# A change to a kernel

A Trainium2 kernel in raw Bass. Each change is traced through the code before it is run; then its result is given, and at the end why.

## The inputs

The reference program's inputs, by name, type and shape:

~~~text
L0_attn_x: float32 [2, 1024, 128]
L0_attn_Wq: float32 [128, 128]
L0_attn_Wk: float32 [128, 128]
L0_attn_Wv: float32 [128, 128]
L0_attn_Wbeta: float32 [128, 32]
L0_attn_bbeta: float32 [32]
L0_attn_Wo: float32 [128, 128]
L0_attn_bo: float32 [128]
L0_attn_ln_gamma: float32 [128]
L0_attn_ln_beta: float32 [128]
L0_ffn_router_w: float32 [8, 128]
L0_ffn_w1: float32 [8, 128, 512]
L0_ffn_w2: float32 [8, 512, 128]
L0_c: float32 [2, 128]
L0_wmod: float32 [128, 768]
~~~

## The kernel

This version passes the check below. Parts that the changes do not touch are left out, as marked.

~~~python
import numpy as np
import concourse.bass as bass
from concourse import mybir
from contextlib import ExitStack
F32 = mybir.dt.float32
BF16 = mybir.dt.bfloat16
U32 = mybir.dt.uint32
ALU = mybir.AluOpType
ACT = mybir.ActivationFunctionType
AX = mybir.AxisListType
P = 128
B, S, DM = 2, 1024, 128
H, DH, C = 16, 8, 2
HC = H * C
ROPE_HALF = DH // 2
NE, FF = 8, 512
TOPK = 2
NTOK = B * S
PAIRS = NTOK * TOPK
CAP = int(1.25 * PAIRS / NE) + 1
LN_EPS = 1e-5
DEN_EPS = 1e-6
TG = 4
GPB = S // (TG * P)
GROUPS = B * GPB
BLK = 32
BPT = P // BLK
SUB = 8
NSUB = BLK // SUB
HG = 4
NHG = H // HG
E1 = DH + 1
HALF = H // 2
SW = HALF * E1
HP = BLK // (C * DH)
PW = HP * E1
NB = TG * BPT
GT = TG * P
RW = DM + 2
CM = CAP - 1
CT = CM // P
ARENA = 24064
ROWS = 12 * 512
NHALF = [(0, 321), (321, 320)]
FT = FF // P
_widths = [("ident", P), ("gk", NSUB * P), ("own", P), ("cq", P), ("ck", P), ("kbias", NSUB),
           ("qmask", NSUB), ("causal", BLK), ("hmask", HG), ("smask", SW), ("tri", P), ("spread", P), ("tile_half", TG * 2 * BPT), ("blk", BPT),
           ("cos", GROUPS * TG * ROPE_HALF), ("sin", GROUPS * TG * ROPE_HALF), ("keep", GROUPS), ("iota", NE), ("pid", TG * TOPK)]
COL, _at = {}, 0
for _n, _w in _widths:
    COL[_n] = slice(_at, _at + _w)
    _at += _w
NCONST = _at
WALL = 3 * DM + HC
ROWV = 3 * DM + HC
def constants():
# ... lines 57 to 81 left out
    tab = lambda f: np.tile(f(ang).astype(np.float32).reshape(S // P, P, ROPE_HALF).transpose(1, 0, 2).reshape(P, -1), (1, B))
    c[:, COL["cos"]] = tab(np.cos)
    c[:, COL["sin"]] = tab(np.sin)
    c[:, COL["keep"]] = (np.arange(GROUPS) % GPB != 0)[None, :]
    c[:, COL["iota"]] = np.arange(NE)[None, :]
    tok = np.arange(TG)[None, :, None] * P + p[:, None, None]
    c[:, COL["pid"]] = (TOPK * tok + np.arange(TOPK)[None, None, :]).reshape(P, -1)
    return c
ROW_PARTS = (range(0, NHALF[1][0] // P), range(NHALF[1][0] // P, CT))
OUT_ORDER = list(range(GROUPS))
POOL_OUT = OUT_ORDER[1::4]
VECTOR_OUT = [g for g in OUT_ORDER if g not in POOL_OUT]
class Event:
    def __init__(self, sem, per, ahead):
        self.sem, self.per, self.ahead = sem, per, per if ahead else 0
    def now(self, step, k=None):
        return step * self.per + (self.ahead + (self.per if k is None else k))
    def before(self, step, k=None):
        assert self.ahead
        return step * self.per + (self.per if k is None else k)
class Part:
    def __init__(self, g, step, lo, hi, banks):
        self.g, self.step, self.lo, self.hi = g, step, lo, hi
        self.n = hi - lo
        self.tiles = range(lo, hi)
        self.T_y, self.T_o, self.T_n, self.T_l, self.T_h = banks
        self.stats = 2 * (2 * lo + 1) if lo else 0
def program(nc, x_d, wall_d, wo_d, rows_d, rwt_d, w1_d, w2_d, ct_d, wmod_d, const_d, bo_d, out_d):
    x_v = x_d.rearrange("b (g t p) c -> (b g) p t c", t=TG, p=P)
    out_v = out_d.rearrange("b (g t p) c -> (b g) p t c", t=TG, p=P)
    disp_d = nc.dram_tensor("dispatched", [ROWS, RW], F32, kind="Internal").ap()
    pair_d = nc.dram_tensor("pair_out", [PAIRS, DM], F32, kind="Internal").ap()
    pair_v = pair_d.rearrange("(g t p k) c -> g p t (k c)", t=TG, p=P, k=TOPK)
    def w1_v(e):
        return w1_d[bass.ds(e, 1), :, :].rearrange("e p f -> p (e f)")
    def w2_v(e):
        return w2_d[bass.ds(e, 1), :, :].rearrange("e (f p) h -> p (e f) h", p=P)
    ctx = ExitStack()
    with ctx:
        def sb(name, shape, dt=F32):
            return ctx.enter_context(nc.sbuf_tensor(name, shape, dt))
        def sem(name):
            return ctx.enter_context(nc.semaphore(name))
        ahead_of = {"dve": [], "act": [], "pe": [], "pool": [], "sp": []}
        def event(name, per, ahead=None):
            e = Event(sem(name), per, ahead)
            if ahead:
                ahead_of[ahead].append(e)
            return e
        const = sb("const", [P, NCONST])
        K = {n: const[:, s] for n, s in COL.items()}
# ... lines 133 to 156 left out
        def carver():
            at = [0]
            def carve(*shape):
                n = int(np.prod(shape))
                v = arena[:, at[0]:at[0] + n]
                at[0] += n
                assert at[0] <= ARENA
                names = "abcd"[:len(shape)]
                return v.rearrange(f"p ({' '.join(names)}) -> p {' '.join(names)}", **dict(zip(names, shape)))
            return carve
        carve = carver()
        X = sb("X", [P, GROUPS, TG * DM])
# ... lines 169 to 237 left out
        w0 = sb("w0", [P, TG])
        carve = carver()
        w1t = sb("w1t", [P, 2, FF])
        w2t = sb("w2t", [P, 2, FT, DM])
        xb = carve(2, CT, RW)
        lastx = sb("lastx", [NE, RW])
        lastT = sb("lastT", [P, NE + 1])
        lastO = sb("lastO", [P, NE])
        lastR = sb("lastR", [NE, DM])
        bT = carve(2, CAP)
        hid = carve(2, FT, CAP)
        oT = carve(2, CAP)
        meta = sb("meta", [P, 2, CT, 2])
        orow = carve(2, CT, DM)
        yb = carve(GROUPS, TG, TOPK, DM)
        ys = carve(GROUPS, TG, DM)
        yo = carve(GROUPS, TG, DM)
        ps = ctx.enter_context(nc.psum_tensor("ps", [P, 8, 512], F32))
# ... lines 256 to 265 left out
        s_ms = sem("memsets")
# ... lines 267 to 362 left out
        w2_in = [event(f"w2_in{u}", 16) for u in range(2)]
        xb_in = [event(f"xb_in{u}", 16) for u in range(2)]
        s_lastx, s_lastT, s_lastT_sb = sem("last_in"), sem("last_T"), sem("last_T_sb")
        bT_ps = [event(f"slots_T_ps{u}", 1) for u in range(2)]
        bT_done = [event(f"slots_T{u}", 3, "dve") for u in range(2)]
        meta_done = [event(f"slot_meta{u}", 1) for u in range(2)]
        up_ps = [event(f"up_ps{u}", 2 * FT, "pe") for u in range(2)]
        hid_done = [event(f"hidden{u}", 2 * FT, "act") for u in range(2)]
        dn_ps = [event(f"down_ps{u}", 2, "pe") for u in range(2)]
        oT_done = [event(f"down_T{u}", 3, "dve") for u in range(2)]
        r_ps = [event(f"rows_ps{u}", 2, "pe") for u in range(2)]
        r_done = [event(f"rows_done{u}", CT, "dve") for u in range(2)]
        osc = [event(f"rows_out{u}", 16 * CT) for u in range(2)]
        outs_left = [event(f"outs_left{u}", 1, "sp") for u in range(2)]
        s_lastO, s_lastR, s_lastS = sem("last_out_T"), sem("last_out_rows"), sem("last_rows_out")
        s_yb = [sem(f"pairs_in{g}") for g in range(GROUPS)]
        s_ys, s_yg, s_yo = sem("pairs_sum"), sem("pairs_gated"), sem("out_ready")
        s_pys, s_pyg, s_pyo = sem("pool_pairs_sum"), sem("pool_pairs_gated"), sem("pool_out_ready")
        s_out = sem("out_written")
        def made(n, a):
            return 2 * (n - 1) + a + 1
        def whole(g):
            return Part(g, g, 0, TG, (T6, T7, T4, T4, T5))
        half_a = Part(GROUPS - 1, GROUPS - 1, 0, TG // 2, (T4, T5, T4, T4, T5))
        half_b = Part(GROUPS - 1, GROUPS, TG // 2, TG, (T6, T7, T6, T6, T7))
        def rope_table(name, g):
            v = K[name].rearrange("p (g t d) -> p g t d", g=GROUPS, t=TG)[:, bass.ds(g, 1), :, :]
            return v.rearrange("p g t d -> p (g t) d").unsqueeze(2).to_broadcast([P, TG, 2 * H, ROPE_HALF])
        def output_gate(g):
            return gate_b[:].rearrange("p b g c -> p (b g) c")[:, g:g + 1, :].to_broadcast([P, TG, DM])
        block = ctx.enter_context(nc.Block())
        def apart(eng):
            eng.sem_inc(s_apart, 1)
        def start_ahead(eng, who):
            for e in ahead_of[who]:
                eng.sem_inc(e.sem, e.ahead)
        @block.sync
        def _(sp):
# ... lines 401 to 412 left out
            for u in range(2):
                sp.dma_start(w1t[:, u, :], w1_v(u)).then_inc(w1_in[u].sem, 16)
                sp.dma_start(w2t[:, u], w2_v(u)).then_inc(w2_in[u].sem, 16)
            sp.wait_ge(s_fillms, 3)
            for n in range(12):
# ... lines 418 to 425 left out
            def slots(e):
                return disp_d[bass.ds(e * CAP, CM), :].rearrange("(p a) c -> p (a c)", a=CT)
            sp.dma_start(xb[:, 0, :, :].rearrange("p a c -> p (a c)"), slots(0)).then_inc(xb_in[0].sem, 16)
            sp.dma_start(lastx[:], disp_d[0:NE * CAP, :].rearrange("(e s) c -> e s c", s=CAP)[:, CM, :]).then_inc(s_lastx, 16)
            sp.dma_start(xb[:, 1, :, :].rearrange("p a c -> p (a c)"), slots(1)).then_inc(xb_in[1].sem, 16)
            def next_slots(u, i):
                sp.wait_ge(bT_ps[u].sem, bT_ps[u].now(i))
                sp.wait_ge(meta_done[u].sem, meta_done[u].now(i))
                sp.dma_start(xb[:, u, :, :].rearrange("p a c -> p (a c)"), slots(i * 2 + (u + 2))).then_inc(xb_in[u].sem, 16)
            def outs_gone(u, i):
                sp.wait_ge(osc[u].sem, osc[u].now(i))
                sp.sem_inc(outs_left[u].sem, 1)
            with sp.Fori(0, NE // 2 - 1) as i:
                next_slots(0, i)
                sp.wait_ge(up_ps[0].sem, up_ps[0].now(i))
                sp.dma_start(w1t[:, 0, :], w1_v(i * 2 + 2)).then_inc(w1_in[0].sem, 16)
                next_slots(1, i)
                sp.wait_ge(dn_ps[0].sem, dn_ps[0].now(i))
                sp.dma_start(w2t[:, 0], w2_v(i * 2 + 2)).then_inc(w2_in[0].sem, 16)
                sp.wait_ge(up_ps[1].sem, up_ps[1].now(i))
                sp.dma_start(w1t[:, 1, :], w1_v(i * 2 + 3)).then_inc(w1_in[1].sem, 16)
                outs_gone(0, i)
                sp.wait_ge(dn_ps[1].sem, dn_ps[1].now(i))
                sp.dma_start(w2t[:, 1], w2_v(i * 2 + 3)).then_inc(w2_in[1].sem, 16)
                outs_gone(1, i)
            next_slots(0, NE // 2 - 1)
            outs_gone(0, NE // 2 - 1)
            for u in range(2):
                sp.wait_ge(osc[u].sem, osc[u].now(NE // 2 - 1))
# ... lines 455 to 463 left out
            sp.wait_ge(s_out, 16 * GROUPS)
        @block.gpsimd
        def _(pool):
            g_ = nc.gpsimd
            g_.memset(half_neg[:], -0.5).then_inc(s_ms, 1)
            g_.memset(ones_row[:], 1.0).then_inc(s_ms, 1)
            g_.memset(ones_b[:], 1.0).then_inc(s_ms, 1)
            start_ahead(pool, "pool")
            pool.wait_ge(s_ms, 3)
            def inv_std(p, n):
                pool.wait_ge(stats_b.sem, stats_b.now(p.g, p.stats + (n + 1) * (2 * p.n + 1)))
                g_.tensor_tensor(rstd[:, 0, p.lo:p.hi], ve[:, 0, p.lo:p.hi], half_neg[:, 0, p.lo:p.hi], ALU.pow).then_inc(rstd_done.sem, 1)
            def gated_rows(p):
                pool.wait_ge(row_done.sem, row_done.now(p.step, 1))
                g_.tensor_tensor(gh[:, p.lo:p.hi], row[:, p.lo:p.hi, 0, 0:DM], group_table(gate_b, p.g, p.n), ALU.mult).then_inc(gh_done.sem, 1)
            def dispatch(p):
                pool.wait_ge(s_filled, 16 * 16)
# ... lines 481 to 489 left out
            def group_table(v, g, tiles=TG):
                return v[:].rearrange("p b g c -> p (b g) c")[:, bass.ds(g, 1), :].to_broadcast([P, tiles, DM])
            def rows_of(v, g):
                return v[:, bass.ds(g, 1), :].rearrange("p g (t c) -> p (g t) c", c=DM)
            def rope_products(g):
                pool.wait_ge(raw_done.sem, raw_done.now(g))
                uv = raw[:, :, 0:2 * DM].rearrange("p t (h r d) -> p t h r d", r=2, d=ROPE_HALF)
                g_.tensor_tensor(m3[:], uv[:, :, :, 0, :], rope_table("sin", g), ALU.mult).then_inc(rope_b.sem, 1)
                g_.tensor_tensor(m4[:], uv[:, :, :, 1, :], rope_table("cos", g), ALU.mult).then_inc(rope_b.sem, 1)
            def residual_bias(g):
                pool.wait_ge(n1_done.sem, n1_done.now(g))
                pool.wait_ge(s_tables, 3)
                x_ = rows_of(X, g)
                g_.tensor_tensor(x_, x_, group_table(attn_b, g), ALU.add).then_inc(xb_done.sem, 1)
            def query_factors(g):
                pool.wait_ge(ex_done.sem, ex_done.now(g))
                g_.tensor_tensor(fq[:], ex[:, 0:TG * HC].unsqueeze(2).to_broadcast([P, TG * HC, NSUB]),
                                 K["qmask"].unsqueeze(1).to_broadcast([P, TG * HC, NSUB]), ALU.mult).then_inc(fq_done.sem, 1)
            def keys_decayed(g):
                pool.wait_ge(phi_done.sem, phi_done.now(g))
                for t in range(TG):
                    f = ex[:, (2 * TG + t) * HC:(2 * TG + t + 1) * HC].rearrange("p (h c) -> p h c", c=C)
                    g_.tensor_tensor(ks[:, t], phi[:, t, H:2 * H, :].unsqueeze(2).to_broadcast([P, H, C, DH]),
                                     f.unsqueeze(3).to_broadcast([P, H, C, DH]), ALU.mult).then_inc(ks_done.sem, 1)
            def mask_scores(g, t):
                pool.wait_ge(s_copied.sem, s_copied.now(g, t + 1))
                if t >= 2:
                    pool.wait_ge(w_done.sem, w_done.now(g, t - 1))
                else:
                    pool.wait_ge(w_done.sem, w_done.before(g, TG - 1 + t))
                g_.tensor_tensor(s_mk[:, t % 2], s_sb[:, t % 2].rearrange("p a (h t) -> p (a h) t", t=BLK),
                                 K["causal"].unsqueeze(1).to_broadcast([P, H, BLK]), ALU.mult).then_inc(s_masked.sem, 1)
# ... lines 522 to 562 left out
            for n, at in enumerate((slice(1, 2), slice(2, GROUPS + 1))):
                pool.wait_ge(stats_a.sem, stats_a.now(0 if n == 0 else GROUPS - 1))
                g_.tensor_tensor(rstd[:, at], ve[:, at], half_neg[:, at], ALU.pow).then_inc(s_rstd, 1)
            pool.wait_ge(s_const, 16)
            rope_products(0)
# ... lines 568 to 573 left out
            with pool.Fori(0, GROUPS - 1) as g:
                pool_body(g, True)
            pool_body(GROUPS - 1, False)
            with pool.Fori(0, NE // 2) as i:
                for u in range(2):
                    for a in range(CT):
                        if a in (r.start for r in ROW_PARTS):
                            pool.wait_ge(r_done[u].sem, r_done[u].now(i, ROW_PARTS[a > 0].stop))
                            apart(pool)
                        pool.indirect_dma_start(pair_d, bass.IndirectOffsetOnAxis(ap=meta[:, u, a, 0:1].bitcast(U32), axis=0),
                                                orow[:, u, a, :], None, bounds_check=PAIRS - 1, oob_is_err=False).then_inc(osc[u].sem, 16)
            pool.wait_ge(s_lastR, 2)
            pool.indirect_dma_start(pair_d, bass.IndirectOffsetOnAxis(ap=lastx[:, DM:DM + 1].bitcast(U32), axis=0),
                                    lastR[:], None, bounds_check=PAIRS - 1, oob_is_err=False).then_inc(s_lastS, 16)
            for n, g in enumerate(POOL_OUT):
                pool.wait_ge(s_yb[g], 16)
                g_.tensor_tensor(ys[:, g], yb[:, g, :, 0, :], yb[:, g, :, 1, :], ALU.add).then_inc(s_pys, 1)
                pool.wait_ge(s_pys, n + 1)
                g_.tensor_tensor(ys[:, g], ys[:, g], output_gate(g), ALU.mult).then_inc(s_pyg, 1)
                pool.wait_ge(s_pyg, n + 1)
                g_.tensor_tensor(yo[:, g].rearrange("p t c -> p (t c)"), ys[:, g].rearrange("p t c -> p (t c)"), X[:, g], ALU.add).then_inc(s_pyo, 1)
        @block.scalar
        def _(act):
# ... lines 597 to 601 left out
            def layer_input(g):
                act.wait_ge(n1T.sem, n1T.now(g))
                act.wait_ge(s_modc_sb, 3)
                a_.activation(hT[:], T4, ACT.Identity, bias=modc[:, 0, bass.ds(g, 1)], scale=modc[:, 1, bass.ds(g, 1)]).then_inc(hT_done.sem, 1)
            def projections(g):
                for t in range(TG):
                    act.wait_ge(proj.sem, proj.now(g, t + 1))
                    a_.copy(raw[:, t, :], ps[:, 5 - t % 2, 0:WALL]).then_inc(raw_done.sem, 1)
            def softplus(g):
                act.wait_ge(zclamp.sem, zclamp.now(g))
                a_.activation(ze[:], zl[:], ACT.Exp, scale=-1.0).then_inc(zexp.sem, 1)
                act.wait_ge(zexp.sem, zexp.now(g))
                a_.activation(zn[:], ze[:], ACT.Ln, bias=1.0).then_inc(zln.sem, 1)
            def factors(g):
                act.wait_ge(expo_ps.sem, expo_ps.now(g))
                for i in range(NSUB):
                    f = a_.activation(fk[:].rearrange("p t h i -> p (t h) i")[:, :, i], T5[:, i * TG * HC:(i + 1) * TG * HC],
                                      ACT.Exp, bias=K["kbias"][:, i:i + 1])
                f.then_inc(fk_done.sem, 1)
                a_.activation(ex[:], T4[:, 0:3 * TG * HC + TG * 2 * BPT], ACT.Exp, scale=-1.0).then_inc(ex_done.sem, 1)
            def feature_exp(g):
                act.wait_ge(rmin_done.sem, rmin_done.now(g))
                a_.activation(rexp[:], rmin[:], ACT.Exp).then_inc(rexp_done.sem, 1)
            def query_factors_T(g):
                act.wait_ge(tfq.sem, tfq.now(g))
                for j in range(HG):
                    f = a_.mul(fqx[:, :, :, j, :].rearrange("p t b s -> p (t b) s"),
                               T5.rearrange("p (n s) -> p n s", s=BLK), K["hmask"][:, j:j + 1])
                f.then_inc(fqx_done.sem, 1)
            def keys_T(g):
                act.wait_ge(tk.sem, tk.now(g))
                a_.copy(kT[:], T4).then_inc(kT_done.sem, 1)
            def values(g):
                act.wait_ge(s_dms, 1)
                act.wait_ge(raw_done.sem, raw_done.now(g))
                a_.copy(v1[:, :, :, 0:DH], raw[:, :, 2 * DM:3 * DM].rearrange("p t (h d) -> p t h d", d=DH)).then_inc(v1_done.sem, 1)
                act.wait_ge(v1_done.sem, v1_done.now(g))
                for j in range(BPT):
                    a_.mul(vx[:, :, j, :], v1[:].rearrange("p t h e -> p t (h e)"), K["blk"][:, j:j + 1]).then_inc(vx_done.sem, 1)
            def queries_T(g):
                for a, bank in enumerate((T4, T5)):
                    act.wait_ge(tqi.sem, tqi.now(g, a + 1))
                    a_.copy(qiT[:, a, :], bank).then_inc(qiT_done.sem, 1)
            def copy_scores(g, t):
                act.wait_ge(sd_group.sem, sd_group.now(g, NHG * (t + 1)))
                if t >= 2:
                    act.wait_ge(s_masked.sem, s_masked.now(g, t - 1))
                else:
                    act.wait_ge(s_masked.sem, s_masked.before(g, TG - 1 + t))
                a_.copy(s_sb[:, t % 2], S_ps).then_inc(s_copied.sem, 1)
            def output_T(p):
                act.wait_ge(yT_ps.sem, yT_ps.now(p.step))
                a_.copy(yT[:, p.lo * P:p.hi * P], p.T_y[:, p.lo * P:p.hi * P]).then_inc(yT_done.sem, 1)
            def second_input(p):
                act.wait_ge(n2T.sem, n2T.now(p.step))
                at = bass.ds(p.g, 1)
                a_.activation(h2T[:, p.lo * P:p.hi * P], p.T_n[:, p.lo * P:p.hi * P], ACT.Identity, bias=modc[:, 2, at], scale=modc[:, 3, at]).then_inc(h2T_done.sem, 1)
            def pair_rows(p):
                act.wait_ge(h2_ps.sem, h2_ps.now(p.step))
                act.wait_ge(rows_left.sem, rows_left.before(p.g))
                for k in range(TOPK):
                    a_.copy(row[:, p.lo:p.hi, k, 0:DM], p.T_h.rearrange("p (t c) -> p t c", c=DM)[:, p.lo:p.hi]).then_inc(row_done.sem, 1)
            def gap(p):
                act.wait_ge(dl_done.sem, dl_done.now(p.step))
                a_.activation(de[:, p.lo:p.hi], dl[:, p.lo:p.hi], ACT.Exp).then_inc(de_done.sem, 1)
# ... lines 667 to 720 left out
            with act.Fori(0, NE // 2) as i:
                for u in range(2):
                    for f in range(FT):
                        for n, (c0, cn) in enumerate(NHALF):
                            k = 2 * f + n
                            act.wait_ge(up_ps[u].sem, up_ps[u].now(i, k + 1))
                            if k == 0:
                                act.wait_ge(dn_ps[u].sem, dn_ps[u].before(i))
                            a_.activation(hid[:, u, f, c0:c0 + cn], ps[:, k % 4, 0:cn], ACT.Silu).then_inc(hid_done[u].sem, 1)
        @block.vector
        def _(dve):
            v_ = nc.vector
            v_.memset(fill[:], 0.0).then_inc(s_fillms, 1)
            v_.memset(zero[:], 0.0).then_inc(s_fillms, 1)
# ... lines 735 to 740 left out
            v_.memset(state[:, 0], 0.0).then_inc(s_state0, 1)
            def layernorm(src, at, done, first, lo=0, hi=TG, ready=None):
                for t in range(lo, hi):
                    if ready:
                        dve.wait_ge(*ready(t))
                    v_.bn_stats(st6[:, at, t, :], src[:, t, :]).then_inc(done, 1)
                for t in range(lo, hi):
                    dve.wait_ge(done, first + (t - lo + 1))
                    apart(dve)
                    v_.bn_aggr(mv[:, at, t, :], st6[:, at, t, :]).then_inc(done, 1)
                dve.wait_ge(done, first + 2 * (hi - lo))
                v_.tensor_scalar(ve[:, at, lo:hi], mv[:, at, lo:hi, 1], LN_EPS, None, ALU.add).then_inc(done, 1)
            def rows_of(v, g):
                return v[:, bass.ds(g, 1), :].rearrange("p g (t c) -> p (g t) c", c=DM)
            def statistics(g):
                dve.wait_ge(s_x if g else s_x0, 16)
                layernorm(rows_of(X, g), g + 1, stats_a.sem, g * (2 * TG + 1))
            def normalised(g):
                dve.wait_ge(s_rstd, 1 if isinstance(g, int) else 2)
                at = bass.ds(g + 1, 1)
                for t in range(TG):
                    v_.tensor_scalar(n1[:, t, :], rows_of(X, g)[:, t, :], mv[:, at, t, 0:1].rearrange("p a o -> p (a o)"),
                                     rstd[:, at, t], ALU.subtract, ALU.mult).then_inc(n1_done.sem, 1)
            def decay_logits(g):
                dve.wait_ge(raw_done.sem, raw_done.now(g))
                v_.tensor_tensor(zn[:], raw[:, :, 3 * DM:WALL], vecs[:, 3 * DM:ROWV].unsqueeze(1).to_broadcast([P, TG, HC]), ALU.add).then_inc(zadd.sem, 1)
                dve.wait_ge(zadd.sem, zadd.now(g))
                v_.tensor_scalar(zl[:], zn[:], -30.0, None, ALU.max).then_inc(zclamp.sem, 1)
            def rope_products(g):
                uv = raw[:, :, 0:2 * DM].rearrange("p t (h r d) -> p t h r d", r=2, d=ROPE_HALF)
                v_.tensor_tensor(m1[:], uv[:, :, :, 0, :], rope_table("cos", g), ALU.mult).then_inc(rope_a.sem, 1)
                v_.tensor_tensor(m2[:], uv[:, :, :, 1, :], rope_table("sin", g), ALU.mult).then_inc(rope_a.sem, 1)
            def rates(g):
                dve.wait_ge(zln.sem, zln.now(g))
                v_.tensor_scalar(rate[:], zn[:], float(-np.log(0.999)), float(-np.log(0.001)), ALU.max, ALU.min).then_inc(rate_done.sem, 1)
                dve.wait_ge(rate_done.sem, rate_done.now(g))
            def block_rates(g):
                dve.wait_ge(sum_ps.sem, sum_ps.now(g))
                v_.tensor_tensor(sums[:], T4[:, 448:448 + BPT].unsqueeze(1).to_broadcast([P, TG * 2, BPT]),
                                 K["tile_half"].rearrange("p (a b) -> p a b", b=BPT), ALU.mult).then_inc(sums_done.sem, 1)
            def rotated(g):
                rv = rot[:].rearrange("p t h (r d) -> p t h r d", d=ROPE_HALF)
                dve.wait_ge(rope_a.sem, rope_a.now(g))
                v_.tensor_tensor(rv[:, :, :, 0, :], m1[:], m2[:], ALU.subtract).then_inc(rot_done.sem, 1)
                dve.wait_ge(rope_b.sem, rope_b.now(g))
                v_.tensor_tensor(rv[:, :, :, 1, :], m3[:], m4[:], ALU.add).then_inc(rot_done.sem, 1)
                dve.wait_ge(rot_done.sem, rot_done.now(g))
                v_.tensor_scalar(rmin[:], rot[:], 0.0, None, ALU.min).then_inc(rmin_done.sem, 1)
# ... lines 789 to 798 left out
            def queries_T(g):
                dve.wait_ge(tq.sem, tq.now(g))
                for j in range(HG):
                    f = v_.tensor_scalar(qx[:, :, :, j, :].rearrange("p t b s -> p (t b) s"),
                                         T4.rearrange("p (n s) -> p n s", s=BLK), K["hmask"][:, j:j + 1], None, ALU.mult)
                f.then_inc(qx_done.sem, 1)
            def factors_T(g):
                dve.wait_ge(tfk.sem, tfk.now(g))
                v_.tensor_copy(fkT[:], T5).then_inc(fkT_done.sem, 1)
            def kept_decays(g):
                dve.wait_ge(ex_done.sem, ex_done.now(g))
                v_.tensor_copy(dec[:], ex[:, 3 * TG * HC:3 * TG * HC + TG * 2 * BPT]).then_inc(dec_done.sem, 1)
# ... lines 811 to 828 left out
            def gated(g, t):
                dve.wait_ge(sd_group.sem, sd_group.now(g, NHG * (t + 1)))
                dve.wait_ge(s_masked.sem, s_masked.now(g, t + 1))
                if t >= 2:
                    dve.wait_ge(att_ps.sem, att_ps.now(g, t - 1))
                else:
                    dve.wait_ge(att_ps.sem, att_ps.before(g, TG - 1 + t))
                v_.tensor_tensor(wts[:, t % 2].rearrange("p (a h) t -> p a (h t)", a=2), s_mk[:, t % 2].rearrange("p (a h) t -> p a (h t)", a=2),
                                 D_ps, ALU.mult).then_inc(w_done.sem, 1)
            def normed(g, t):
                dve.wait_ge(att_ps.sem, att_ps.now(g, t + 1))
                ov_ = O_ps.rearrange("p (h e) -> p h e", e=E1)
                v_.tensor_scalar(den[:, t, :], ov_[:, :, DH], DEN_EPS, None, ALU.add).then_inc(den_done.sem, 1)
                dve.wait_ge(den_done.sem, den_done.now(g, t + 1))
                v_.reciprocal(rden[:, t, :], den[:, t, :]).then_inc(rden_done.sem, 1)
                dve.wait_ge(rden_done.sem, rden_done.now(g, t + 1))
                v_.tensor_tensor(y[:, t], ov_[:, :, 0:DH], rden[:, t, :].unsqueeze(2).to_broadcast([P, H, DH]), ALU.mult).then_inc(y_done.sem, 1)
# ... lines 846 to 856 left out
            def second_norm(p):
                layernorm(x2, 0, stats_b.sem, stats_b.now(p.g, p.stats + 2 * p.n + 1), p.lo, p.hi,
                          ready=lambda t: (x2_done.sem, x2_done.now(p.g, t + 1)))
                dve.wait_ge(rstd_done.sem, rstd_done.now(p.step, 2))
                for t in p.tiles:
                    v_.tensor_scalar(n2[:, t, :], x2[:, t, :], mv[:, 0, t, 0:1], rstd[:, 0, t:t + 1], ALU.subtract, ALU.mult).then_inc(n2_done.sem, 1)
# ... lines 863 to 913 left out
            def residual(p):
                dve.wait_ge(gh_done.sem, gh_done.now(p.step))
                x_ = rows_of(X, p.g)[:, p.lo:p.hi, :]
                v_.tensor_tensor(x_, x2[:, p.lo:p.hi, :], gh[:, p.lo:p.hi, :], ALU.add).then_inc(base_done.sem, 1)
# ... lines 918 to 1019 left out
            for n in range(2):
                v_.scalar_tensor_tensor(gates[:, :, n, :], gsign[:, :, n, :], -1.0, gabs[:, :, n, :], ALU.add, ALU.mult).then_inc(s_gate, 1)
            dve.wait_ge(s_gate, 7)
            dve.wait_ge(s_vecs, 1)
            def per_group(v):
                return v.unsqueeze(2).to_broadcast([P, B, GPB, DM])
# ... lines 1026 to 1032 left out
            def last_slots():
                v_.memset(lastT[:, NE:NE + 1], 0.0).then_inc(s_lastT_sb, 1)
                dve.wait_ge(s_lastT, 1)
                v_.tensor_copy(lastT[:, 0:NE], T4[:, 0:NE]).then_inc(s_lastT_sb, 1)
                dve.wait_ge(s_lastT_sb, 2)
            def slots_T(u, i, e):
                dve.wait_ge(bT_ps[u].sem, bT_ps[u].now(i))
                dve.wait_ge(up_ps[u].sem, up_ps[u].before(i))
                v_.tensor_copy(bT[:, u, 0:512], ps[:, 0, :]).then_inc(bT_done[u].sem, 1)
                v_.tensor_copy(bT[:, u, 512:CM], ps[:, 1, 0:P]).then_inc(bT_done[u].sem, 1)
                if isinstance(e, int):
                    last_slots()
                v_.tensor_copy(bT[:, u, CM:CAP], lastT[:, bass.ds(e, 1)] if not isinstance(e, int) else lastT[:, e:e + 1]).then_inc(bT_done[u].sem, 1)
            def slot_meta(u, i):
                dve.wait_ge(xb_in[u].sem, xb_in[u].now(i))
                dve.wait_ge(outs_left[u].sem, outs_left[u].before(i))
                v_.tensor_copy(meta[:, u], xb[:, u, :, DM:RW]).then_inc(meta_done[u].sem, 1)
            def down_T(u, i, only=None):
                for n, (c0, cn) in enumerate(NHALF):
                    if only in (None, n):
                        dve.wait_ge(dn_ps[u].sem, dn_ps[u].now(i, n + 1))
                        if n == 0:
                            dve.wait_ge(r_ps[u].sem, r_ps[u].before(i))
                        v_.tensor_copy(oT[:, u, c0:c0 + cn], ps[:, 4 + n, 0:cn]).then_inc(oT_done[u].sem, 1)
                if only != 0:
                    dve.wait_ge(oT_done[u].sem, oT_done[u].now(i, 2))
                    v_.tensor_copy(lastO[:, bass.ds(i * 2 + u, 1)], oT[:, u, CM:CAP]).then_inc(oT_done[u].sem, 1)
            def rows(u, i, part):
                dve.wait_ge(r_ps[u].sem, r_ps[u].now(i, part + 1))
                if part == 0:
                    dve.wait_ge(outs_left[u].sem, outs_left[u].before(i))
                for n, a in enumerate(ROW_PARTS[part]):
                    v_.tensor_scalar(orow[:, u, a, :], ps[:, 6 + part, n * P:(n + 1) * P], meta[:, u, a, 1:2], None, ALU.mult).then_inc(r_done[u].sem, 1)
            slots_T(0, 0, 0)
            slot_meta(0, 0)
            with dve.Fori(0, NE // 2) as i:
                slots_T(1, i, i * 2 + 1)
                down_T(0, i)
                slot_meta(1, i)
                rows(0, i, 0)
                rows(0, i, 1)
                down_T(1, i, 0)
                slots_T(0, i + 1, i * 2 + 2)
                rows(1, i, 0)
                down_T(1, i, 1)
                rows(1, i, 1)
                slot_meta(0, i + 1)
            dve.wait_ge(s_lastO, 1)
            v_.tensor_scalar(lastR[:], T4[0:NE, 0:P], lastx[:, DM + 1:RW], None, ALU.mult).then_inc(s_lastR, 2)
            for n, g in enumerate(VECTOR_OUT):
                dve.wait_ge(s_yb[g], 16)
                v_.tensor_tensor(ys[:, g], yb[:, g, :, 0, :], yb[:, g, :, 1, :], ALU.add).then_inc(s_ys, 1)
                dve.wait_ge(s_ys, n + 1)
                v_.tensor_tensor(ys[:, g], ys[:, g], output_gate(g), ALU.mult).then_inc(s_yg, 1)
                dve.wait_ge(s_yg, n + 1)
                v_.tensor_tensor(yo[:, g].rearrange("p t c -> p (t c)"), ys[:, g].rearrange("p t c -> p (t c)"), X[:, g], ALU.add).then_inc(s_yo, 1)
        @block.tensor
        def _(pe):
            mm = nc.tensor.matmul
            start_ahead(pe, "pe")
            pe.wait_ge(s_vec, 16)
            pe.wait_ge(s_ms, 3)
            mm(ps[:, 1, 0:ROWV], ones_row[:], vec_row[:], start=True, stop=True).then_inc(s_vecp, 1)
            pe.wait_ge(s_wmod, 16)
            pe.wait_ge(s_csilu, 1)
            for n, j in enumerate((0, 1, 3, 4)):
                f = mm(ps[:, 0, n * B:(n + 1) * B], wmod[:, j * DM:(j + 1) * DM], c_silu[:], start=True, stop=True)
            f.then_inc(s_modc, 1)
            pe.wait_ge(s_const, 16)
            pe.wait_ge(s_wall, 16)
            def tr(out, in_, **kw):
                return nc.tensor.transpose(out, in_, ident[0:in_.shape[0], 0:in_.shape[0]])
            def norm_T(g):
                pe.wait_ge(n1_done.sem, n1_done.now(g))
                for t in range(TG):
                    f = tr(T4[:, t * P:(t + 1) * P], n1[:, t, :])
                f.then_inc(n1T.sem, 1)
            def project(g):
                pe.wait_ge(hT_done.sem, hT_done.now(g))
                for t in range(TG):
                    if t >= 2:
                        pe.wait_ge(raw_done.sem, raw_done.now(g, t - 1))
                    mm(ps[:, 5 - t % 2, 0:WALL], hT[:, t * P:(t + 1) * P], wall[:], start=True, stop=True).then_inc(proj.sem, 1)
            def exponents(g):
                pe.wait_ge(raw_done.sem, raw_done.now(g))
                pe.wait_ge(rate_done.sem, rate_done.now(g))
                rv = rate[:].rearrange("p t h -> p (t h)")
                mm(T4[:, 448:448 + BPT], rv, K["blk"], start=True, stop=True).then_inc(sum_ps.sem, 1)
                for i in range(NSUB):
                    f = mm(T5[:, i * TG * HC:(i + 1) * TG * HC], K["gk"][:, i * P:(i + 1) * P], rv, start=True, stop=True)
# ... lines 1123 to 1126 left out
                mm(T4[:, 3 * TG * HC:3 * TG * HC + TG * 2 * BPT], K["spread"], sums[:].rearrange("p a b -> p (a b)"),
                   start=True, stop=True).then_inc(expo_ps.sem, 1)
            def query_T(g):
                pe.wait_ge(phi_done.sem, phi_done.now(g))
# ... lines 1131 to 1148 left out
            def decayed_query_T(g):
                pe.wait_ge(qi_done.sem, qi_done.now(g))
                pe.wait_ge(kT_done.sem, kT_done.now(g))
                pe.wait_ge(fkT_done.sem, fkT_done.now(g))
                for a in range(2):
                    for t in range(TG):
                        f = tr(ps[:, 4 + a, t * P:(t + 1) * P], qi[:, t, a * HALF:(a + 1) * HALF].rearrange("p h c d -> p (h c d)"))
                    f.then_inc(tqi.sem, 1)
# ... lines 1157 to 1203 left out
            def tile_ahead(g, t):
                adds(g, t)
                scores(g, t)
            def output_T(p):
                pe.wait_ge(y_done.sem, y_done.now(p.g, p.hi))
                for t in p.tiles:
                    f = tr(p.T_y[:, t * P:(t + 1) * P], y[:, t].rearrange("p h d -> p (h d)"))
                f.then_inc(yT_ps.sem, 1)
            def input_back(p):
                if p.T_o is T7:
                    pe.wait_ge(st_done.sem, st_done.now(p.g))
                pe.wait_ge(keep_done.sem, keep_done.now(p.g))
                for t in p.tiles:
                    mm(p.T_o[:, t * P:(t + 1) * P], h_keep[:, t * P:(t + 1) * P], ident, start=(t == p.lo), stop=False,
                       skip_group_check=True)
            def out_project(p):
                pe.wait_ge(yT_done.sem, yT_done.now(p.step))
                for t in p.tiles:
                    f = mm(p.T_o[:, t * P:(t + 1) * P], yT[:, t * P:(t + 1) * P], wo[:], start=False, stop=True,
                           skip_group_check=True)
                f.then_inc(o_ps.sem, 1)
            def second_T(p):
                pe.wait_ge(n2_done.sem, n2_done.now(p.g, p.hi))
                for t in p.tiles:
                    f = tr(p.T_n[:, t * P:(t + 1) * P], n2[:, t, :])
                f.then_inc(n2T.sem, 1)
            def route(p):
                pe.wait_ge(h2T_done.sem, h2T_done.now(p.step))
                for t in p.tiles:
                    f = mm(p.T_l[:, t * NE:(t + 1) * NE], h2T[:, t * P:(t + 1) * P], rwt[:], start=True, stop=True)
                f.then_inc(lg_ps.sem, 1)
                for t in p.tiles:
                    f = tr(p.T_h[:, t * P:(t + 1) * P], h2T[:, t * P:(t + 1) * P])
                f.then_inc(h2_ps.sem, 1)
            def ranks(p):
                pe.wait_ge(lg_done.sem, lg_done.now(p.step))
                pe.wait_ge(pre_done.sem, pre_done.now(p.g, p.hi + 1))
                rk_o = p.T_l[:, 64 + p.lo * NE:64 + p.hi * NE]
                mm(rk_o, tri_b[:], msk[:, p.lo:p.hi].rearrange("p t e -> p (t e)"), start=True, stop=False)
                mm(rk_o, ones_b[:], pre[:, p.lo:p.hi, :].rearrange("p t e -> p (t e)"), start=False, stop=True).then_inc(rk_ps.sem, 1)
# ... lines 1244 to 1310 left out
            def slots_T(u, i):
                pe.wait_ge(xb_in[u].sem, xb_in[u].now(i))
                if u == 0:
                    pe.wait_ge(bT_done[1].sem, bT_done[1].before(i))
                    pe.wait_ge(hid_done[1].sem, hid_done[1].before(i, 2 * FT - 2))
                else:
                    pe.wait_ge(bT_done[0].sem, bT_done[0].now(i))
                    pe.wait_ge(hid_done[0].sem, hid_done[0].now(i, 2 * FT - 2))
                for a in range(CT):
                    f = tr(ps[:, a // 4, (a % 4) * P:(a % 4 + 1) * P], xb[:, u, a, 0:DM])
                f.then_inc(bT_ps[u].sem, 1)
            def up(u, i):
                pe.wait_ge(w1_in[u].sem, w1_in[u].now(i))
                pe.wait_ge(bT_done[u].sem, bT_done[u].now(i))
                for f in range(FT):
                    for n, (c0, cn) in enumerate(NHALF):
                        k = 2 * f + n
                        if k >= 4:
                            pe.wait_ge(hid_done[u].sem, hid_done[u].now(i, k - 3))
                        elif k >= 2 and u:
                            pe.wait_ge(hid_done[0].sem, hid_done[0].now(i, 2 * FT - 3 + k))
                        elif k >= 2:
                            pe.wait_ge(hid_done[1].sem, hid_done[1].before(i, 2 * FT - 3 + k))
                        mm(ps[:, k % 4, 0:cn], w1t[:, u, f * P:(f + 1) * P], bT[:, u, c0:c0 + cn], start=True, stop=True).then_inc(up_ps[u].sem, 1)
            def down(u, i, n):
                c0, cn = NHALF[n]
                if n == 0:
                    pe.wait_ge(w2_in[u].sem, w2_in[u].now(i))
                if u:
                    pe.wait_ge(oT_done[0].sem, oT_done[0].now(i, n + 1))
                else:
                    pe.wait_ge(oT_done[1].sem, oT_done[1].before(i, n + 1))
                for f in range(FT):
                    pe.wait_ge(hid_done[u].sem, hid_done[u].now(i, 2 * f + n + 1))
                    m = mm(ps[:, 4 + n, 0:cn], w2t[:, u, f, :], hid[:, u, f, c0:c0 + cn], start=(f == 0), stop=(f == FT - 1))
                m.then_inc(dn_ps[u].sem, 1)
            def rows(u, i, part):
                pe.wait_ge(oT_done[u].sem, oT_done[u].now(i, part + 1))
                if u:
                    pe.wait_ge(r_done[0].sem, r_done[0].now(i, ROW_PARTS[part].stop))
                else:
                    pe.wait_ge(r_done[1].sem, r_done[1].before(i, ROW_PARTS[part].stop))
                for n, a in enumerate(ROW_PARTS[part]):
                    f = tr(ps[:, 6 + part, n * P:(n + 1) * P], oT[:, u, a * P:(a + 1) * P])
                f.then_inc(r_ps[u].sem, 1)
            slots_T(0, 0)
            pe.wait_ge(s_lastx, 16)
            tr(T4[:, 0:NE], lastx[:, 0:DM]).then_inc(s_lastT, 1)
            with pe.Fori(0, NE // 2) as i:
                up(0, i)
                slots_T(1, i)
                down(0, i, 0)
                down(0, i, 1)
                up(1, i)
                rows(0, i, 0)
                rows(0, i, 1)
                down(1, i, 0)
                slots_T(0, i + 1)
                rows(1, i, 0)
                down(1, i, 1)
                rows(1, i, 1)
            pe.wait_ge(oT_done[1].sem, oT_done[1].now(NE // 2 - 1))
            tr(T4[0:NE, 0:P], lastO[:]).then_inc(s_lastO, 1)
_OUT = ((B, S, DM), "float32")
def kernel(**inputs):
    import concourse.bacc as _bacc
    from concourse.bass_utils import run_bass_kernel_spmd as _run
    a = {k: np.asarray(v) for k, v in inputs.items()}
    arrays = {
        "x": a["L0_attn_x"],
        "wall": np.concatenate([a["L0_attn_Wq"], a["L0_attn_Wk"], a["L0_attn_Wv"], a["L0_attn_Wbeta"]], axis=1),
        "wo": a["L0_attn_Wo"],
        "rows": np.concatenate([a["L0_attn_bo"], a["L0_attn_ln_gamma"], a["L0_attn_ln_beta"], a["L0_attn_bbeta"]])[None, :],
        "rwt": a["L0_ffn_router_w"].T,
        "w1": a["L0_ffn_w1"],
        "w2": a["L0_ffn_w2"],
        "ct": a["L0_c"].T,
        "wmod": a["L0_wmod"],
        "constants": constants(),
        "bo": a["L0_attn_bo"][:, None],
    }
    arrays = {f"in_{k}": np.ascontiguousarray(v) for k, v in arrays.items()}
    nc = _bacc.Bacc("TRN2", target_bir_lowering=False, num_devices=1)
    args = [nc.dram_tensor(n, v.shape, mybir.dt.from_np(v.dtype), kind="ExternalInput").ap() for n, v in arrays.items()]
    out = nc.dram_tensor("out", _OUT[0], F32, kind="ExternalOutput").ap()
    program(nc, *args, out)
    r = _run(nc, [arrays], core_ids=[0])
    return r.results[0]["out"]
~~~

## The check

Each version is built for the chip and then run in the instruction-level simulator with its race detector on. The run must end, and the outputs must be finite and agree with the reference within bounds. A version can fail by a data race, a semaphore race, a deadlock, NaN or inf, wrong values, a read of memory that it has not written, or a refusal by the build. The simulator fills memory that was never written with NaN and refuses most reads of bytes that still belong to an earlier tile.

## Change 1, to the kernel above

~~~diff
--- before.py
+++ after.py
@@ -41,7 +41,8 @@
 CT = CM // P
 ARENA = 24064
 ROWS = 12 * 512
-NHALF = [(0, 321), (321, 320)]
+CH = (CT + 1) // 2 * P
+NHALF = [(0, CH), (CH, CAP - CH)]
 FT = FF // P
 _widths = [("ident", P), ("gk", NSUB * P), ("own", P), ("cq", P), ("ck", P), ("kbias", NSUB),
            ("qmask", NSUB), ("causal", BLK), ("hmask", HG), ("smask", SW), ("tri", P), ("spread", P), ("tile_half", TG * 2 * BPT), ("blk", BPT),
@@ -87,7 +88,6 @@
     tok = np.arange(TG)[None, :, None] * P + p[:, None, None]
     c[:, COL["pid"]] = (TOPK * tok + np.arange(TOPK)[None, None, :]).reshape(P, -1)
     return c
-ROW_PARTS = (range(0, NHALF[1][0] // P), range(NHALF[1][0] // P, CT))
 OUT_ORDER = list(range(GROUPS))
 POOL_OUT = OUT_ORDER[1::4]
 VECTOR_OUT = [g for g in OUT_ORDER if g not in POOL_OUT]
@@ -241,12 +241,13 @@
         w2t = sb("w2t", [P, 2, FT, DM])
         xb = carve(2, CT, RW)
         lastx = sb("lastx", [NE, RW])
+        last_p = sb("last_p", [P, 2, DM])
+        ones_col = sb("ones_col", [P, 1])
         lastT = sb("lastT", [P, NE + 1])
         lastO = sb("lastO", [P, NE])
         lastR = sb("lastR", [NE, DM])
         bT = carve(2, CAP)
         hid = carve(2, FT, CAP)
-        oT = carve(2, CAP)
         meta = sb("meta", [P, 2, CT, 2])
         orow = carve(2, CT, DM)
         yb = carve(GROUPS, TG, TOPK, DM)
@@ -368,10 +369,9 @@
         meta_done = [event(f"slot_meta{u}", 1) for u in range(2)]
         up_ps = [event(f"up_ps{u}", 2 * FT, "pe") for u in range(2)]
         hid_done = [event(f"hidden{u}", 2 * FT, "act") for u in range(2)]
-        dn_ps = [event(f"down_ps{u}", 2, "pe") for u in range(2)]
-        oT_done = [event(f"down_T{u}", 3, "dve") for u in range(2)]
-        r_ps = [event(f"rows_ps{u}", 2, "pe") for u in range(2)]
-        r_done = [event(f"rows_done{u}", CT, "dve") for u in range(2)]
+        r_ps = [event(f"rows_ps{u}", CT, "pe") for u in range(2)]
+        last_done = [event(f"last_products{u}", FT) for u in range(2)]
+        r_done = [event(f"rows_done{u}", CT + 1, "dve") for u in range(2)]
         osc = [event(f"rows_out{u}", 16 * CT) for u in range(2)]
         outs_left = [event(f"outs_left{u}", 1, "sp") for u in range(2)]
         s_lastO, s_lastR, s_lastS = sem("last_out_T"), sem("last_out_rows"), sem("last_rows_out")
@@ -388,6 +388,8 @@
         def rope_table(name, g):
             v = K[name].rearrange("p (g t d) -> p g t d", g=GROUPS, t=TG)[:, bass.ds(g, 1), :, :]
             return v.rearrange("p g t d -> p (g t) d").unsqueeze(2).to_broadcast([P, TG, 2 * H, ROPE_HALF])
+        def row_bank(u, a):
+            return ps[:, 4 + (u * CT + a) % 4, :]
         def output_gate(g):
             return gate_b[:].rearrange("p b g c -> p (b g) c")[:, g:g + 1, :].to_broadcast([P, TG, DM])
         block = ctx.enter_context(nc.Block())
@@ -440,12 +442,12 @@
                 sp.wait_ge(up_ps[0].sem, up_ps[0].now(i))
                 sp.dma_start(w1t[:, 0, :], w1_v(i * 2 + 2)).then_inc(w1_in[0].sem, 16)
                 next_slots(1, i)
-                sp.wait_ge(dn_ps[0].sem, dn_ps[0].now(i))
+                sp.wait_ge(r_ps[0].sem, r_ps[0].now(i))
                 sp.dma_start(w2t[:, 0], w2_v(i * 2 + 2)).then_inc(w2_in[0].sem, 16)
                 sp.wait_ge(up_ps[1].sem, up_ps[1].now(i))
                 sp.dma_start(w1t[:, 1, :], w1_v(i * 2 + 3)).then_inc(w1_in[1].sem, 16)
                 outs_gone(0, i)
-                sp.wait_ge(dn_ps[1].sem, dn_ps[1].now(i))
+                sp.wait_ge(r_ps[1].sem, r_ps[1].now(i))
                 sp.dma_start(w2t[:, 1], w2_v(i * 2 + 3)).then_inc(w2_in[1].sem, 16)
                 outs_gone(1, i)
             next_slots(0, NE // 2 - 1)
@@ -467,9 +469,10 @@
             g_ = nc.gpsimd
             g_.memset(half_neg[:], -0.5).then_inc(s_ms, 1)
             g_.memset(ones_row[:], 1.0).then_inc(s_ms, 1)
+            g_.memset(ones_col[:], 1.0).then_inc(s_ms, 1)
             g_.memset(ones_b[:], 1.0).then_inc(s_ms, 1)
             start_ahead(pool, "pool")
-            pool.wait_ge(s_ms, 3)
+            pool.wait_ge(s_ms, 4)
             def inv_std(p, n):
                 pool.wait_ge(stats_b.sem, stats_b.now(p.g, p.stats + (n + 1) * (2 * p.n + 1)))
                 g_.tensor_tensor(rstd[:, 0, p.lo:p.hi], ve[:, 0, p.lo:p.hi], half_neg[:, 0, p.lo:p.hi], ALU.pow).then_inc(rstd_done.sem, 1)
@@ -577,9 +580,8 @@
             with pool.Fori(0, NE // 2) as i:
                 for u in range(2):
                     for a in range(CT):
-                        if a in (r.start for r in ROW_PARTS):
-                            pool.wait_ge(r_done[u].sem, r_done[u].now(i, ROW_PARTS[a > 0].stop))
-                            apart(pool)
+                        pool.wait_ge(r_done[u].sem, r_done[u].now(i, a + 1))
+                        apart(pool)
                         pool.indirect_dma_start(pair_d, bass.IndirectOffsetOnAxis(ap=meta[:, u, a, 0:1].bitcast(U32), axis=0),
                                                 orow[:, u, a, :], None, bounds_check=PAIRS - 1, oob_is_err=False).then_inc(osc[u].sem, 16)
             pool.wait_ge(s_lastR, 2)
@@ -725,7 +727,7 @@
                             k = 2 * f + n
                             act.wait_ge(up_ps[u].sem, up_ps[u].now(i, k + 1))
                             if k == 0:
-                                act.wait_ge(dn_ps[u].sem, dn_ps[u].before(i))
+                                act.wait_ge(r_ps[u].sem, r_ps[u].before(i))
                             a_.activation(hid[:, u, f, c0:c0 + cn], ps[:, k % 4, 0:cn], ACT.Silu).then_inc(hid_done[u].sem, 1)
         @block.vector
         def _(dve):
@@ -1047,35 +1049,36 @@
                 dve.wait_ge(xb_in[u].sem, xb_in[u].now(i))
                 dve.wait_ge(outs_left[u].sem, outs_left[u].before(i))
                 v_.tensor_copy(meta[:, u], xb[:, u, :, DM:RW]).then_inc(meta_done[u].sem, 1)
-            def down_T(u, i, only=None):
-                for n, (c0, cn) in enumerate(NHALF):
-                    if only in (None, n):
-                        dve.wait_ge(dn_ps[u].sem, dn_ps[u].now(i, n + 1))
-                        if n == 0:
-                            dve.wait_ge(r_ps[u].sem, r_ps[u].before(i))
-                        v_.tensor_copy(oT[:, u, c0:c0 + cn], ps[:, 4 + n, 0:cn]).then_inc(oT_done[u].sem, 1)
-                if only != 0:
-                    dve.wait_ge(oT_done[u].sem, oT_done[u].now(i, 2))
-                    v_.tensor_copy(lastO[:, bass.ds(i * 2 + u, 1)], oT[:, u, CM:CAP]).then_inc(oT_done[u].sem, 1)
-            def rows(u, i, part):
-                dve.wait_ge(r_ps[u].sem, r_ps[u].now(i, part + 1))
-                if part == 0:
+            def rows(u, i, lo, hi):
+                if lo == 0:
+                    dve.wait_ge(meta_done[u].sem, meta_done[u].now(i))
                     dve.wait_ge(outs_left[u].sem, outs_left[u].before(i))
-                for n, a in enumerate(ROW_PARTS[part]):
-                    v_.tensor_scalar(orow[:, u, a, :], ps[:, 6 + part, n * P:(n + 1) * P], meta[:, u, a, 1:2], None, ALU.mult).then_inc(r_done[u].sem, 1)
+                for a in range(lo, hi):
+                    dve.wait_ge(r_ps[u].sem, r_ps[u].now(i, a + 1))
+                    v_.tensor_scalar(orow[:, u, a, :], row_bank(u, a)[:, 0:P], meta[:, u, a, 1:2], None, ALU.mult).then_inc(r_done[u].sem, 1)
+            def last_products(u, i):
+                dve.wait_ge(w2_in[u].sem, w2_in[u].now(i))
+                dve.wait_ge(hid_done[u].sem, hid_done[u].now(i))
+                v_.tensor_scalar(last_p[:, u], w2t[:, u, 0, :], hid[:, u, 0, CM:CAP], None, ALU.mult).then_inc(last_done[u].sem, 1)
+                for f in range(1, FT):
+                    dve.wait_ge(last_done[u].sem, last_done[u].now(i, f))
+                    v_.scalar_tensor_tensor(last_p[:, u], w2t[:, u, f, :], hid[:, u, f, CM:CAP], last_p[:, u], ALU.mult, ALU.add).then_inc(last_done[u].sem, 1)
+            def last_out(u, i):
+                v_.tensor_copy(lastO[:, bass.ds(i * 2 + u, 1)], row_bank(u, CT - 1)[:, P:P + 1]).then_inc(r_done[u].sem, 1)
             slots_T(0, 0, 0)
             slot_meta(0, 0)
             with dve.Fori(0, NE // 2) as i:
                 slots_T(1, i, i * 2 + 1)
-                down_T(0, i)
+                rows(0, i, 0, 2)
                 slot_meta(1, i)
-                rows(0, i, 0)
-                rows(0, i, 1)
-                down_T(1, i, 0)
+                last_products(0, i)
+                rows(0, i, 2, CT)
+                last_out(0, i)
                 slots_T(0, i + 1, i * 2 + 2)
-                rows(1, i, 0)
-                down_T(1, i, 1)
-                rows(1, i, 1)
+                rows(1, i, 0, 2)
+                last_products(1, i)
+                rows(1, i, 2, CT)
+                last_out(1, i)
                 slot_meta(0, i + 1)
             dve.wait_ge(s_lastO, 1)
             v_.tensor_scalar(lastR[:], T4[0:NE, 0:P], lastx[:, DM + 1:RW], None, ALU.mult).then_inc(s_lastR, 2)
@@ -1091,7 +1094,7 @@
             mm = nc.tensor.matmul
             start_ahead(pe, "pe")
             pe.wait_ge(s_vec, 16)
-            pe.wait_ge(s_ms, 3)
+            pe.wait_ge(s_ms, 4)
             mm(ps[:, 1, 0:ROWV], ones_row[:], vec_row[:], start=True, stop=True).then_inc(s_vecp, 1)
             pe.wait_ge(s_wmod, 16)
             pe.wait_ge(s_csilu, 1)
@@ -1332,44 +1335,34 @@
                         elif k >= 2:
                             pe.wait_ge(hid_done[1].sem, hid_done[1].before(i, 2 * FT - 3 + k))
                         mm(ps[:, k % 4, 0:cn], w1t[:, u, f * P:(f + 1) * P], bT[:, u, c0:c0 + cn], start=True, stop=True).then_inc(up_ps[u].sem, 1)
-            def down(u, i, n):
-                c0, cn = NHALF[n]
-                if n == 0:
-                    pe.wait_ge(w2_in[u].sem, w2_in[u].now(i))
+            def down(u, i):
+                pe.wait_ge(w2_in[u].sem, w2_in[u].now(i))
                 if u:
-                    pe.wait_ge(oT_done[0].sem, oT_done[0].now(i, n + 1))
+                    pe.wait_ge(r_done[0].sem, r_done[0].now(i))
                 else:
-                    pe.wait_ge(oT_done[1].sem, oT_done[1].before(i, n + 1))
-                for f in range(FT):
-                    pe.wait_ge(hid_done[u].sem, hid_done[u].now(i, 2 * f + n + 1))
-                    m = mm(ps[:, 4 + n, 0:cn], w2t[:, u, f, :], hid[:, u, f, c0:c0 + cn], start=(f == 0), stop=(f == FT - 1))
-                m.then_inc(dn_ps[u].sem, 1)
-            def rows(u, i, part):
-                pe.wait_ge(oT_done[u].sem, oT_done[u].now(i, part + 1))
-                if u:
-                    pe.wait_ge(r_done[0].sem, r_done[0].now(i, ROW_PARTS[part].stop))
-                else:
-                    pe.wait_ge(r_done[1].sem, r_done[1].before(i, ROW_PARTS[part].stop))
-                for n, a in enumerate(ROW_PARTS[part]):
-                    f = tr(ps[:, 6 + part, n * P:(n + 1) * P], oT[:, u, a * P:(a + 1) * P])
-                f.then_inc(r_ps[u].sem, 1)
+                    pe.wait_ge(r_done[1].sem, r_done[1].before(i))
+                for a in range(CT):
+                    if a >= 4:
+                        pe.wait_ge(r_done[u].sem, r_done[u].now(i, a - 3))
+                    if a == CT - 1:
+                        pe.wait_ge(last_done[u].sem, last_done[u].now(i))
+                        mm(row_bank(u, a)[:, P:P + 1], last_p[:, u], ones_col[:], start=True, stop=True)
+                    for f in range(FT):
+                        pe.wait_ge(hid_done[u].sem, hid_done[u].now(i, 2 * f + 1 + (a * P >= CH)))
+                        m = mm(row_bank(u, a)[:, 0:P], hid[:, u, f, a * P:(a + 1) * P], w2t[:, u, f, :], start=(f == 0), stop=(f == FT - 1))
+                    m.then_inc(r_ps[u].sem, 1)
             slots_T(0, 0)
             pe.wait_ge(s_lastx, 16)
             tr(T4[:, 0:NE], lastx[:, 0:DM]).then_inc(s_lastT, 1)
             with pe.Fori(0, NE // 2) as i:
                 up(0, i)
                 slots_T(1, i)
-                down(0, i, 0)
-                down(0, i, 1)
+                down(0, i)
                 up(1, i)
-                rows(0, i, 0)
-                rows(0, i, 1)
-                down(1, i, 0)
                 slots_T(0, i + 1)
-                rows(1, i, 0)
-                down(1, i, 1)
-                rows(1, i, 1)
-            pe.wait_ge(oT_done[1].sem, oT_done[1].now(NE // 2 - 1))
+                down(1, i)
+            for u in range(2):
+                pe.wait_ge(r_done[u].sem, r_done[u].now(NE // 2 - 1))
             tr(T4[0:NE, 0:P], lastO[:]).then_inc(s_lastO, 1)
 _OUT = ((B, S, DM), "float32")
 def kernel(**inputs):
~~~

### Trace

1. Hunks, in order. `CH`/`NHALF` become (0,384),(384,257); `ROW_PARTS` goes. New SBUF `last_p` [P,2,128] and `ones_col` [P,1]; `oT` leaves the arena. `dn_ps` and `oT_done` go; `r_ps` per 5 (ahead pe), `last_done` per 4 with no ahead, `r_done` per 6 (ahead dve). New `row_bank(u,a)` = bank 4+(5u+a)%4. SP guards `w2t` by `r_ps`. Pool memsets `ones_col`, and `s_ms` is waited for at 4. Pool waits per row block. ACT's k==0 wait is on `r_ps`. DVE gets `rows`, `last_products`, `last_out` and a new loop order. PE gets a new `down`, its `rows` go, and the final waits are on `r_done`.

2. Constants. CAP = int(640)+1 = 641, CM = 640, CT = 5, CH = 3*128 = 384. Halves of 384 and 257 columns cover 641, and each fits one 512-column bank. `bT` is still copied as 0:512, 512:640 and 640:641.

3. Is `hid` ready per block? `down` waits for `2 * f + 1 + (a * P >= CH)`. Blocks 0 to 2 end at column 384 and need k=2f, count 2f+1. Block 3 starts at 384 and block 4 ends at 640; both need count 2f+2. ACT writes `hid[..., c0:c0+cn]` in order k=2f+n, so the counts match exactly.

4. Arithmetic. `mm(row_bank(u, a)[:, 0:P], hid[...], w2t[:, u, f, :])` contracts over FF partitions and gives [slot, channel], the layout that the transposed `oT` used to give. For slot 640, `last_p[p,c]` sums `w2t*hid` over f, and the matmul with `ones_col` sums over p and gives channel c on partition c. `last_out` puts it in column 2i+u of `lastO`. Eight columns are written over four trips and two u.

5. Does the extra matmul in the bank of block 4 spoil accumulation? Column 128 is written with start and stop before the group on columns 0:128 starts. The f=0 start clears written bits over the bank, but the Trainium skill's PSUM page says that data stay. No later matmul of the group touches column 128. The value survives until `last_out`.

6. Banks. u=0 uses 4,5,6,7,4; u=1 uses 5,6,7,4,5. Block 4 reuses block 0's bank after `r_done[u].now(i, a - 3)`: for u=0, i=0 that is 6+1 = 7, block 0's read. At i=2 it is 12+6+1 = 19, after 6+12 = 18 from before. The column-128 matmul stands below this wait. `down(1,i)` waits for `r_done[0].now(i)`, which includes `last_out`; `down(0,i)` waits for `r_done[1].before(i)` = 6i+6. No two engines meet in banks 4 to 7.

7. Bank 4 on entry: `tr(T4[:, 0:NE], lastx...)` is read in `last_slots`, before the third `bT_done[0]` increment, for which `up(0,0)` waits. Banks 6 and 7 are now written earlier than before. The first `slots_T` waits for `xb_in[0]`, a load of the dispatched rows. The SP lines between and the dispatch's wait on `row_done` are left out; the chain from the T_h copies through `row_done` to the dispatch precedes it, and PE's own writes are in order.

8. Is column 128 complete when DVE reads it? The small matmul has no increment. The Trainium skill's TensorE page says that matmuls complete in program order, and the fifth `r_ps` increment sits on a later one. `rows(u,i,2,CT)` waits for 5i+5+5 before `last_out`.

9. `last_products`. DVE waits for `w2_in[u].now(i)` and `hid_done[u].now(i)` = 8i+16, all eight. Each f waits for 4i+f, so the running sum is waited for, as same-engine reads need. PE waits for 4i+4. The next trip's write of `last_p[:, u]` follows DVE's wait on the fifth `r_ps` of this trip, after the matmul that reads it. The `scalar_tensor_tensor` takes tensor, scalar, tensor, op, op as the gates call does; all inputs start at partition 0 in SBUF, and in-place overlap is exact.

10. Refilled operands. SP reloads `w2t[:, 0]` after `r_ps[0].now(i)`. Does that cover DVE's reads? The fifth `r_ps` comes after PE's wait on `last_done`, so all four products have read. ACT's overwrite of `hid` waits for `r_ps[u].before(i)`, which covers PE and, by the same chain, DVE's column 640. It also orders the next `w2_in` increments after DVE's wait.

11. Rows. `orow` is rewritten after `outs_left[u].before(i)`. `meta` is ready by the added `meta_done` wait. Removed `down_T` waits guarded only `oT` and `dn_ps` banks, both gone. Pool's block a waits for 6i+6+a+1, the a-th row's increment; `last_out` is sixth and follows. `slot_meta` overwrites `meta` after all five scatters, each of which follows its row's read.

12. Deadlock, trip 0. PE: `up(0)`, `slots_T(1)`, blocks 0 to 3, then block 4 wants r_done=7 and last_done=4. DVE: `slots_T(1)`, rows 0 and 1, `slot_meta(1)` (xb_in[1]=16, outs_left ahead), products, which need `w2_in` and `hid`. It then waits for rows 2 and 3, already issued, and row 4, released by last_done. PE goes to `up(1)`, needing `bT_done[1]`, done. `slots_T(0,1)` needs xb_in[0]=32: SP `next_slots(0,0)` needs bT_ps and meta_done, both early. DVE's `slots_T(0,1)` matches it before rows(1).

13. Middle trip 2: `slot_meta(1,2)` needs outs_left[1] from SP's trip 1, which needs r_ps[1] of trip 1 and the scatters; none depends on trip 2. Last trip 3: SP's loop has ended; `next_slots(0,3)` feeds `slots_T(0,4)`, and `outs_gone(0,3)` frees `slot_meta(0,4)`. PE's end waits for r_done = 18+12 = 30 = 6+24. No cycle appears.

14. `s_ms`: four pool memsets, and both printed waits are 4, so `ones_b`, last in order, is covered. Whether a left-out line waits for 3 cannot be seen.

15. Arena: `orow` starts at 7710 instead of 8992, and `yb`, `ys`, `yo` move down alike. Do old attention buffers there still have readers? `orow` is written by DVE after PE's first `down`, which follows dispatched rows, ACT's `hid` and DVE's own earlier work; `yb` loads come later still. `bT` and `hid` keep their addresses. Growth is 1028 bytes per partition, while the whole SBUF total cannot be formed.

16. Legality: fp32 outputs to PSUM, N=1 or 128, PE inputs in SBUF, `ones_col` written by Pool. Pool touches no PSUM. Semaphores fall by four in number.

17. Weighing: no fault found. The riskiest new access is DVE's read of `w2t` and `hid` column 640 beside their refills; `pe.wait_ge(last_done[u].sem, last_done[u].now(i))` before the fifth `r_ps` closes it. The version is expected to pass; remaining doubt lies in left-out lines and total space.

Verdict before the run: it passes the check (chance of passing: 89 in 100).

### Result

The version passed the check.

## Why change 1 passed

A near version failed with a data race:

~~~text
RaceCondition: Single-core race (core 0)
READ(meta) without proper synchronization with prior op WRITE(meta) which is DVE instruction #622, but this READ is only synchronized with DVE instructions through #621.
Prior Instruction I-1830 : DVE TensorCopy wait:S[outs_left0]>=1 out=[dt.float32@meta_set:[[20, 128], [1, 10]]] in=[dt.float32@arena_set+128:[[24064, 128], [130, 5], [1, 2]]]  update:S[slot_meta0]++1
[cut]
~~~

From that version to this one (the hunks that bear on the fault; 7 others are left out):

~~~diff
--- before.py
+++ after.py
@@ -1052,23 +1050,34 @@
                 dve.wait_ge(outs_left[u].sem, outs_left[u].before(i))
                 v_.tensor_copy(meta[:, u], xb[:, u, :, DM:RW]).then_inc(meta_done[u].sem, 1)
-            def rows(u, i, part):
-                dve.wait_ge(r_ps[u].sem, r_ps[u].now(i, 2 * part + 1))
-                if part == 0:
+            def rows(u, i, lo, hi):
+                if lo == 0:
+                    dve.wait_ge(meta_done[u].sem, meta_done[u].now(i))
                     dve.wait_ge(outs_left[u].sem, outs_left[u].before(i))
-                for n, a in enumerate(ROW_PARTS[part]):
-                    v_.tensor_scalar(orow[:, u, a, :], row_banks(u, part)[:, n * P:(n + 1) * P], meta[:, u, a, 1:2], None, ALU.mult).then_inc(r_done[u].sem, 1)
-                if part == 0:
-                    dve.wait_ge(r_ps[u].sem, r_ps[u].now(i, 2))
-                    v_.tensor_copy(lastO[:, bass.ds(i * 2 + u, 1)], last_col(u)).then_inc(r_done[u].sem, 1)
+                for a in range(lo, hi):
+                    dve.wait_ge(r_ps[u].sem, r_ps[u].now(i, a + 1))
+                    v_.tensor_scalar(orow[:, u, a, :], row_bank(u, a)[:, 0:P], meta[:, u, a, 1:2], None, ALU.mult).then_inc(r_done[u].sem, 1)
+            def last_products(u, i):
+                dve.wait_ge(w2_in[u].sem, w2_in[u].now(i))
+                dve.wait_ge(hid_done[u].sem, hid_done[u].now(i))
+                v_.tensor_scalar(last_p[:, u], w2t[:, u, 0, :], hid[:, u, 0, CM:CAP], None, ALU.mult).then_inc(last_done[u].sem, 1)
+                for f in range(1, FT):
+                    dve.wait_ge(last_done[u].sem, last_done[u].now(i, f))
+                    v_.scalar_tensor_tensor(last_p[:, u], w2t[:, u, f, :], hid[:, u, f, CM:CAP], last_p[:, u], ALU.mult, ALU.add).then_inc(last_done[u].sem, 1)
+            def last_out(u, i):
+                v_.tensor_copy(lastO[:, bass.ds(i * 2 + u, 1)], row_bank(u, CT - 1)[:, P:P + 1]).then_inc(r_done[u].sem, 1)
             slots_T(0, 0, 0)
             slot_meta(0, 0)
             with dve.Fori(0, NE // 2) as i:
                 slots_T(1, i, i * 2 + 1)
+                rows(0, i, 0, 2)
                 slot_meta(1, i)
-                rows(0, i, 0)
-                rows(0, i, 1)
+                last_products(0, i)
+                rows(0, i, 2, CT)
+                last_out(0, i)
                 slots_T(0, i + 1, i * 2 + 2)
-                rows(1, i, 0)
-                rows(1, i, 1)
+                rows(1, i, 0, 2)
+                last_products(1, i)
+                rows(1, i, 2, CT)
+                last_out(1, i)
                 slot_meta(0, i + 1)
             dve.wait_ge(s_lastO, 1)
@@ -1329,19 +1338,18 @@
             def down(u, i):
                 pe.wait_ge(w2_in[u].sem, w2_in[u].now(i))
-                def part(j):
-                    pe.wait_ge(r_done[u].sem, r_done[u].before(i, ROW_COUNT[j]))
-                    for n, a in enumerate(ROW_PARTS[j]):
-                        for f in range(FT):
-                            pe.wait_ge(hid_done[u].sem, hid_done[u].now(i, 2 * f + j + 1))
-                            m = mm(row_banks(u, j)[:, n * P:(n + 1) * P], hid[:, u, f, a * P:(a + 1) * P], w2t[:, u, f, :],
-                                   start=(f == 0), stop=(f == FT - 1))
+                if u:
+                    pe.wait_ge(r_done[0].sem, r_done[0].now(i))
+                else:
+                    pe.wait_ge(r_done[1].sem, r_done[1].before(i))
+                for a in range(CT):
+                    if a >= 4:
+                        pe.wait_ge(r_done[u].sem, r_done[u].now(i, a - 3))
+                    if a == CT - 1:
+                        pe.wait_ge(last_done[u].sem, last_done[u].now(i))
+                        mm(row_bank(u, a)[:, P:P + 1], last_p[:, u], ones_col[:], start=True, stop=True)
+                    for f in range(FT):
+                        pe.wait_ge(hid_done[u].sem, hid_done[u].now(i, 2 * f + 1 + (a * P >= CH)))
+                        m = mm(row_bank(u, a)[:, 0:P], hid[:, u, f, a * P:(a + 1) * P], w2t[:, u, f, :], start=(f == 0), stop=(f == FT - 1))
                     m.then_inc(r_ps[u].sem, 1)
-                part(0)
-                pe.wait_ge(hid_done[u].sem, hid_done[u].now(i))
-                pe.wait_ge(r_done[u].sem, r_done[u].before(i))
-                for f in range(FT):
-                    m = mm(last_col(u), w2t[:, u, f, :], hid[:, u, f, CM:CAP], start=(f == 0), stop=(f == FT - 1))
-                m.then_inc(r_ps[u].sem, 1)
-                part(1)
             slots_T(0, 0)
             pe.wait_ge(s_lastx, 16)
~~~

The easiest place to break was `rows`, where DVE reads `meta[:, u, a, 1:2]` as a pointer scalar after `slot_meta` wrote it on the same engine.

In the original kernel the order came by way of PE. `down_T` stood after `slot_meta(u, i)` on DVE, PE's `rows` waited for `oT_done`, and DVE's `rows` waited for `r_ps`. Removing `down_T` removes that chain. `dve.wait_ge(meta_done[u].sem, meta_done[u].now(i))`, value i+1, replaces it directly.

The near version has no such wait. Its first read waits for `r_ps[0]`. PE's path to that increment saw `bT_done[0]`, whose last copy stands just before `slot_meta(0, 0)`. This fits "only synchronized with DVE instructions through #621" against the `slot_meta0` write #622. The message does not name the reader; the DVE `rows(0, 0, 0)` is likely.

The rule is in the message, and the Trainium skill's VectorE page agrees that queue order does not make a same-engine read-after-write safe. Later Pool reads of `meta` follow `r_done`, hence this wait.

On a chip. No chip run of this version is shown, and a pass in the simulator leaves that open.

The trace in hindsight. The forecast was right. Step 11 decided it: "`meta` is ready by the added `meta_done` wait". The same step is false in "Removed `down_T` waits guarded only `oT` and `dn_ps` banks": the `oT_done` chain also ordered the `meta` write before `rows`. Step 16 is false in "Semaphores fall by four": four go (`dn_ps`, `oT_done`) and two `last_done` come, so they fall by two. Step 17 named `last_done` as the riskiest place, while the near run failed at `meta`. Steps 7, 14 and 15 rested partly on left-out lines; the pass settles their doubts about bank reuse, `s_ms`, arena reuse and total space for the check.

To carry over. When a change removes a PSUM-to-SBUF copy and its semaphore, list every earlier read and write on that engine that the semaphore's increments also ordered, such as the write of a pointer scalar, and find or add a wait or an explicit drain for each.
